# A change to a kernel

A Trainium2 kernel in raw Bass. Each change is traced through the code before it is run; then its result is given, and at the end why.

## The inputs

The reference program's inputs, by name, type and shape:

~~~text
x: float32 [4, 512, 512]
fside_BxSxS_0: float32 [4, 512, 512]
cond_512: float32 [4, 128]
L0_cond_w: float32 [512]
L0_cond_u: float32 [512]
L0_ffn_rms_weight: float32 [512]
L0_ffn_router_w: float32 [512, 8]
L0_ffn_w_gate: float32 [8, 512, 256]
L0_ffn_w_up: float32 [8, 512, 256]
L0_ffn_w_down: float32 [8, 256, 512]
L0_ffn_sw_gate: float32 [512, 256]
L0_ffn_sw_up: float32 [512, 256]
L0_ffn_sw_down: float32 [256, 512]
L1_cond_w: float32 [512]
L1_cond_u: float32 [512]
L1_ffn_gate_w: float32 [32, 512]
L1_ffn_w1: float32 [32, 512, 352]
L1_ffn_w2: float32 [32, 352, 512]
L1_ffn_w3: float32 [32, 512, 352]
L1_ffn_sw1: float32 [512, 704]
L1_ffn_sw2: float32 [704, 512]
L1_ffn_sw3: float32 [512, 704]
~~~

## The kernel

This version passes the check below. Parts that the changes do not touch are left out, as marked.

~~~python
from contextlib import ExitStack
import concourse.bass as bass
from concourse import mybir
P = 128
T = 2048
D = 512
NT = T // P
ROWS = T + 512
CAP = 512
F32 = mybir.dt.float32
F16 = mybir.dt.float16
I32 = mybir.dt.int32
# ... lines 13 to 16 left out
XS = 8.0
WS = 64.0
UN = 1.0 / (XS * WS)
E30 = 10686474581524.463
EXPERTS = (8, 32)
TOPK = (2, 6)
INNER = (256, 352)
NKS = (2, 3)
# ... lines 25 to 30 stand in the diff
    if n < R0:
        return "shared", 0, n
    if n < S1:
        return "routed", 0, n - R0
    if n < R1:
# ... lines 36 to 38 left out
    what, l, j = kind(n)
# ... lines 40 to 42 left out
def xslot(n):
    what, l, j = kind(n)
    if l == 0:
        return n
    return S1 + j // 2 if what == "shared" else 71 + j
# ... lines 48 to 54 stand in the diff
        for c in range(3):
            out.append((0, e, c * 1024, 1024, e * 3072 + c * 1024, "pool" if 3 <= len(out) < 15 or len(out) % 2 else "dve"))
# ... lines 57 to 70 stand in the diff
def gate_step(i):
    return min(i + 5, 15) if i < 12 else 16
def stages():
    done = dict(load=0, hi=0, lo=0)
    def loads(n, upto):
        for _ in range(n):
# ... lines 77 to 80 left out
    def splits(n, low=True):
        for _ in range(n):
# ... lines 83 to 91 left out
    def weights(n, upto):
        for _ in range(n):
            yield from loads(2, upto)
            yield from splits(1)
            yield from loads(2, upto)
# ... lines 97 to 325 left out
        yield from splits(1, low=False)
# ... lines 327 to 465 left out
    for j in range(3):
        yield "gather", R1 + j
    yield from shared(31, "gu")
    yield from shared(29, "down")
# ... lines 470 to 501 stand in the diff
    for n in range(NBLK):
        o, _, last = finished(n)
        if last:
            how = "add" if n >= R1 or n < R0 else "store"
            had[how, o % 4] = had.get((how, o % 4), 0) + 1
            out.append((how, had[how, o % 4]))
    return out
OUT = outputs()
def build(nc, xtok, fT, cst, svec, cond, rout, gatew, W0, W1, Y1):
    with ExitStack() as ctx:
        ctx.enter_context(nc.allow_low_precision(reason="sums of at most 16 ones are exact in float16"))
        def sb(name, shape, dt=F32):
            return ctx.enter_context(nc.sbuf_tensor(name, shape, dt))
        def sem(name):
            return ctx.enter_context(nc.semaphore(name))
        X = [nc.dram_tensor(f"xrows{l}", [ROWS, D + 32 * l], F32, kind="Internal").ap() for l in range(2)]
# ... lines 518 to 522 left out
        psG = [[ctx.enter_context(nc.psum_tensor(f"psG{a}{c}", [P, 512], F32)) for c in range(2)] for a in range(2)]
        psX = ctx.enter_context(nc.psum_tensor("psX", [P, 512], F32))
        psH = ctx.enter_context(nc.psum_tensor("psH", [P, 512], F32))
        psO = [ctx.enter_context(nc.psum_tensor(f"psO{a}", [P, 512], F32)) for a in range(2)]
# ... lines 527 to 541 left out
        Whi = sb("Whi", [P, 9 * 3072], F16)
        Wlo = sb("Wlo", [P, 9 * 3072], F16)
# ... lines 544 to 548 left out
        FD = [sb(f"wkFD{i}", [P, 512]) for i in range(2)]
        FN = [sb(f"wkFN{i}", [P, 512]) for i in range(2)]
        RT = [sb(f"RT{i}", [P, 4, 512]) for i in range(2)]
# ... lines 552 to 558 stand in the diff
        X1 = [K[0], K[1], EU[0], EU[1], EK, EKV]
        PK = [[FD[0], FN[0]], [FD[1], FN[1]]]
        WSL = sb("WSL", [P, 8])
        H32 = [sb(f"H32{i}", [P, 384]) for i in range(2)]
        HSall = sb("HS", [P, 1536], F16)
# ... lines 564 to 574 left out
        OH = sb("OH", [P, 4 * 6 * 32])
# ... lines 576 to 590 left out
        le = sb("le", [P, 39, 8], F16)
        pos1 = le[:, :, :].rearrange("p j e -> p (j e)")[:, 0:256].bitcast(F32)
        wk0 = sb("wk0", [P, NT, 2])
# ... lines 594 to 602 stand in the diff
        d_x = [sem(f"d_x{i}") for i in range(6)]
        d_y = [sem(f"d_y{i}") for i in range(6)]
        d_pick = [sem(f"d_pick{i}") for i in range(2)]
        d_first = sem("d_first")
# ... lines 607 to 612 stand in the diff
        d_base = [sem(f"d_base{i}") for i in range(2)]
        d_back = [sem(f"d_back{i}") for i in range(8)]
        d_store = [sem(f"d_store{i}") for i in range(4)]
        d_add = [sem(f"d_add{i}") for i in range(4)]
        s_zero, s_c16, s_cs0, s_cs1, s_dec, s_one, s_gain, s_exw, s_half, s_rms, s_rw = (sem(n) for n in (
            "s_zero", "s_c16", "s_cs0", "s_cs1", "s_dec", "s_one", "s_gain", "s_exw", "s_half", "s_rms", "s_rw"))
        (k_ekr, k_eu, k_min, k_ekv, k_fd, k_fn, k_gd, k_gn, k_sd, k_sn, k_den, k_euv, k_num, k_rec, k_out,
         k_turned, k_rt) = (sem(n) for n in (
             "k_ekr", "k_eu", "k_min", "k_ekv", "k_fd", "k_fn", "k_gd", "k_gn", "k_sd", "k_sn", "k_den", "k_euv",
             "k_num", "k_rec", "k_out", "k_turned", "k_rt"))
        f_part, f_x1, f_tanh, f_gate, f_sq, f_var, f_pow, f_turned, f_ht, f_hi, f_lo, f_lgm, f_lg = (sem(n) for n in (
            "f_part", "f_x1", "f_tanh", "f_gate", "f_sq", "f_var", "f_pow", "f_turned", "f_ht", "f_hi", "f_lo", "f_lgm", "f_lg"))
        r_sub, r_ex, r_et, r_mask, r_wd, r_red, r_pos, r_posr, r_hot, r_tab, r_idx, r_cnt, r_cni, r_exp, r_wk, r_sl = (
            sem(n) for n in ("r_sub", "r_ex", "r_et", "r_mask", "r_wd", "r_red", "r_pos", "r_posr", "r_hot", "r_tab",
                             "r_idx", "r_cnt", "r_cni", "r_exp", "r_wk", "r_sl"))
        v_link = sem("v_link")
        w_scl, w_hi, w_lov, w_lop = (sem(n) for n in ("w_scl", "w_hi", "w_lov", "w_lop"))
# ... lines 630 to 635 stand in the diff
        def unit(n):
            l, b = BATCHES[n // 4]
            return l, b, n % 4
        def tile(f):
            return divmod(f, NT)
        def low(k):
            who, count = low_count(k)
            return (w_lov if who == "dve" else w_lop), count
        def last_pieces(n):
            what, l, j = kind(n)
            if l == 0:
                ks = range(3) if what == "shared" else range(3, 27)
            else:
                m = j % 2 if what == "shared" else 2 + j // 4
                ks = range(27 + 4 * m, 31 + 4 * m)
            return sorted({PIECES[k][5]: k for k in ks}.values())
        def staged(k):
            l, e, c0, cw, at, who = PIECES[k]
            if k in AHEAD:
                m = AHEAD.index(k)
                to = AHEAD_AT[m // 2]
                return (Whi, Wlo)[m % 2][:, to:to + 2 * cw].bitcast(F32), d_ahead[m], 16
            m = RING.index(k)
            return ST[m % 2][:, 0:cw], d_w[m % 2], 16 * (m // 2 + 1)
# ... lines 660 to 666 left out
        def bank(o):
            return 0 if S1 <= o < 71 else o % 2
# ... lines 669 to 672 left out
        def landed(eng, o):
            how, count = OUT[o]
            eng.wait_ge((d_store if how == "store" else d_add)[o % 4], 16 * count)
        def place_of(z):
            if z < 11:
                return XSp[(z + 2) % 4][:, :, :].rearrange("p x c -> p (x c)")
            if z == 11:
# ... lines 680 to 696 stand in the diff
            else:
                x_there(eng, z)
        def x_free(eng, z):
            if z < S1:
                eng.wait_ge(b_gu, z + 1)
# ... lines 702 to 708 stand in the diff
            return psX if n < KX else psG[0][1]
        def f_bank(f):
            return psG[0][1] if f < 11 or f in (12, 14) else psX
        def f_room(f):
            return OT[:, 0:512] if f in (11, 13, 15) else HT32[:, :]
        def hs(n):
            l = kind(n)[1]
            return HS[l][n % 3 if l == 0 else n % 2]
        def h_bank(n):
            return psX if R0 - 1 <= n < S1 and n % 2 else psH
        def h_free(eng, n):
# ... lines 720 to 725 stand in the diff
            return 4 * i // 16 * 4 + 4 if l == 0 else (24 + i // 4 * 4 + 4 if i < 8 else 32)
        block = ctx.enter_context(nc.Block())
        @block.sync
        def _(eng):
            def setup(_):
                for dst, src in ((C[:, :], cst), (sv[:, :], svec), (cnd[:, :, :], cond),
                                 (rw[0][:, :, :], rout), (rw[1][:, :, :], gatew)):
                    S.dma_start(dst, src).then_inc(d_const, 16)
            def dummies(_):
                eng.wait_ge(s_zero, 1)
                for k in range(4):
                    rows = slice(T + P * k, T + P * k + P)
                    for dst, w in ((X[0], D), (X[1], D + 32), (Y1, D)):
                        S.dma_start(dst[rows, :], zero[:, 0:w]).then_inc(d_zero, 16)
            def first(g):
                S.dma_start(Y0[g * 256:g * 256 + 256, :], xtok[g * 256:g * 256 + 256, :]).then_inc(d_first, 16)
            def k_load(n):
# ... lines 743 to 746 left out
                S.dma_start(K[n % 2][:, :], fT[c * P:c * P + P, b * 512:b * 512 + 512]).then_inc(d_k[n % 2], 16)
            def k_store(bb):
                b = BATCHES[bb][1]
                eng.wait_ge(k_rt, 4 * bb + 4)
                S.dma_start(BASE[(b - 2) * 512:(b - 1) * 512, :].rearrange("(q p) c -> p q c", p=P),
                            RT[b % 2][:, :, :]).then_inc(d_base[b % 2], 16)
            def k_back(i):
                eng.wait_ge(f_gate, NT + i - 8 + 1)
                eng.wait_ge(k_rt, 32)
                S.dma_start(RT[i // 4 % 2][:, i % 4, :], BASE[(i - 8) * P:(i - 7) * P, :]).then_inc(d_back[i - 8], 16)
            def x_load(f):
                if f >= 6:
                    eng.wait_ge(f_turned, f - 5)
                    eng.wait_ge(f_lo, f - 5)
                if f == 4:
                    eng.wait_ge(d_zero, 16 * 12)
                S.dma_start(XR[f % 6], xtok[f * P:f * P + P, :]).then_inc(d_x[f % 6], 16)
            def y_load(i):
# ... lines 765 to 770 left out
                S.dma_start(X1[i % 6][:, :], Y0[i * P:i * P + P, :]).then_inc(d_y[i % 6], 16)
            def row(f):
                l, i = tile(f)
                eng.wait_ge(f_lo, f + 1)
                S.dma_start(X[l][i * P:i * P + P, 0:D],
                            place_of(i if l == 0 else S1 + i).bitcast(F32)).then_inc(d_row[f % 6], 16)
            def x_turn(z):
# ... lines 778 to 792 stand in the diff
                    return
                eng.wait_ge(r_wd, b + 1)
                S.dma_start(X[1][b * 512:b * 512 + 512, D:D + 32].rearrange("(q p) e -> p q e", p=P),
                            Wd[b % 2][:, :, :]).then_inc(d_gatew[b % 2], 16)
            def w_load(k):
                l, e, c0, cw, at, who = PIECES[k]
                if k not in AHEAD and k >= 2:
                    eng.wait_ge(*low(RING[RING.index(k) - 2]))
                if k in AHEAD and l == 1:
                    eng.wait_ge(b_down, R0 + {24576: 0, 0: NT, 3072: 2 * NT}[AHEAD_AT[AHEAD.index(k) // 2]])
                at, there, count = staged(k)
                S.dma_start(at, WD[l][e][:, c0:c0 + cw]).then_inc(there, 16)
            def down(n):
                what, l, j = kind(n)
                o, first, last = finished(n)
                if what == "shared" and l == 1 and last:
                    i = j // 2
                    eng.wait_ge(b_outv, shared_of(o))
                    S.dma_start(Y[l][i * P:i * P + P, :], OB[o % 4][:, :]).then_inc(d_store[o % 4], 16)
                if what == "routed" and l == 0:
                    eng.wait_ge(b_outa, routed_of(o))
                    S.dma_start(SL[j * P:j * P + P, :], OB[o % 4][:, :]).then_inc(d_store[o % 4], 16)
            def end(_):
                for k in range(4):
                    eng.wait_ge(d_add[k], 16 * max(c for o, (w, c) in enumerate(OUT) if w == "add" and o % 4 == k))
# ... lines 818 to 825 left out
        def _(eng):
            def k_mul(n):
# ... lines 828 to 830 left out
                G.tensor_tensor(EKV[:, :], EK[:, :], K[n % 2][:, :], ALU.mult).then_inc(k_ekv, 1)
            def k_num_(n):
# ... lines 833 to 836 left out
                G.tensor_tensor(FN[n % 2][:, :], FN[n % 2][:, :], EU[n % 2][:, :], ALU.add).then_inc(k_num, 1)
            def f_var_(f):
# ... lines 839 to 841 left out
                G.tensor_tensor(sm[:, f, 2:3], sm[:, f, 1:2], half[:, :], ALU.pow).then_inc(f_pow, 1)
            def w_lo(k):
# ... lines 844 to 854 stand in the diff
                    for f in range(NT * l + 10, NT * l + 16):
                        eng.wait_ge(d_row[f % 6], 16 * rows_stored(f))
# ... lines 857 to 878 stand in the diff
                if what == "shared" and l == 0:
                    eng.wait_ge(b_out0, n + 1)
                    eng.wait_ge(d_first, 16 * (j // 2 + 1))
                    G.dma_start(Y0[j * P:j * P + P, :], OB[o % 4][:, :], accum_op=ALU.add).then_inc(d_add[o % 4], 16)
                if what == "shared" or l == 0:
                    return
                eng.wait_ge(b_outa, routed_of(o))
# ... lines 886 to 888 left out
                G.indirect_dma_start(
                    out=Y1[:, :], out_offset=bass.IndirectOffsetOnAxis(ap=idx[1][:, j:j + 1], axis=0),
                    in_=OB[o % 4][:, :], in_offset=None, compute_op=ALU.add).then_inc(d_add[o % 4], 16)
            def pick(i):
# ... lines 893 to 899 left out
                for k in range(2):
                    G.indirect_dma_start(
                        out=PK[i % 2][k][:, :], out_offset=None, in_=SL[:, :],
                        in_offset=bass.IndirectOffsetOnAxis(ap=sl0[:, 2 * i + k:2 * i + k + 1], axis=0)
# ... lines 904 to 909 left out
        def _(eng):
# ... lines 911 to 928 left out
            def k_fwd(n):
                l, b, c = unit(n)
                gain = dcg[:, l, c, b:b + 1]
# ... lines 932 to 966 left out
            def f_sq_(f):
# ... lines 968 to 970 left out
                A.activation(squares[:, 0:512], XR[f % 6], ACT.Square, accum_out=sm[:, f, 0:1]).then_inc(f_sq, 1)
            def f_hi_(f):
# ... lines 973 to 985 left out
                A.activation(place_of(z)[:, 0:512], XR[f % 6], ACT.Copy,
                             scale=sm[:, f, 2:3] if l == 0 else XS).then_inc(f_hi, 1)
            def f_turn(f):
                eng.wait_ge(f_turned, f + 1)
                if f >= 1:
                    eng.wait_ge(f_lgm, f - 1 if 11 <= f < NT else f)
                A.copy(f_room(f), f_bank(f)[:, :]).then_inc(f_ht, 1)
            def r_top(g):
# ... lines 994 to 996 left out
                A.activation(ex[:, :, 0:E], ex[:, :, 0:E], ACT.Exp).then_inc(r_ex, 1)
                if l == 0:
                    A.activation(et[:, :, 0:K_], et[:, :, 0:K_], ACT.Exp).then_inc(r_et, 1)
            def w_hi_(k):
                l, e, c0, cw, at, who = PIECES[k]
                st, there, count = staged(k)
                hi = Whi[:, at:at + cw]
                eng.wait_ge(there, count)
# ... lines 1005 to 1011 stand in the diff
                    for j in AHEAD[4:6] + AHEAD[8:]:
                        eng.wait_ge(*low(j))
                if spare(k) is not None:
                    eng.wait_ge(b_down, spare(k) + 1)
# ... lines 1016 to 1022 left out
                else:
                    op = A.activation(st if who == "pool" else hi, st, ACT.Copy, scale=WS)
                if who == "pool":
                    op.then_inc(w_scl, 1)
                    eng.wait_ge(w_scl, low_count(k)[1])
                    A.copy(hi, st).then_inc(w_hi, 1)
                else:
# ... lines 1030 to 1037 stand in the diff
                eng.wait_ge(b_gu, n + 1)
                if n >= 2:
                    eng.wait_ge(b_ht, n - 1)
                A.activation(H32[a][:, 0:F], psG[a][0][:, 0:F], ACT.Tanh, scale=0.5 * UN).then_inc(b_tanh, 1)
            def h_turn(n):
# ... lines 1043 to 1045 left out
                if l == 0:
                    if n >= 3:
                        eng.wait_ge(b_down, n - 2)
                    A.activation(hs(n)[:, 0, 0:w], bank_[:, 0:w], ACT.Copy, scale=-1.0).then_inc(b_hshi, 1)
# ... lines 1050 to 1055 stand in the diff
                A.activation(hs(n)[:, 1, 0:w], h_bank(n)[:, 0:w], ACT.Copy, scale=-1.0).then_inc(b_hslo, 1)
            def down(n):
                what, l, j = kind(n)
# ... lines 1059 to 1061 left out
                eng.wait_ge(b_down, n + 1)
                if o >= 4:
                    landed(eng, o - 4)
                if what == "shared":
                    A.activation(OB[o % 4][:, :], psO[bank(o)][:, :], ACT.Copy, scale=UN).then_inc(b_out0, 1)
                    return
                scale = UN
                if l == 1:
                    eng.wait_ge(b_wsl, j + 1)
                    scale = WSL[:, n % 8:n % 8 + 1]
# ... lines 1072 to 1078 stand in the diff
        @block.vector
        def _(eng):
            links = [0]
            def after(op):
                links[0] += 1
                op.then_inc(v_link, 1)
                eng.wait_ge(v_link, links[0])
            def setup(_):
# ... lines 1087 to 1093 left out
                V.tensor_scalar(rmsw[:, :], sv[:, 16:20], WS, None, ALU.mult).then_inc(s_rms, 1)
# ... lines 1095 to 1097 left out
                V.tensor_reduce(cs[:, 0, 0:4], cnd[:, :, :], AX_X, ALU.add).then_inc(s_cs0, 1)
# ... lines 1099 to 1182 left out
            def f_lo_(f):
                l, i = tile(f)
                z = f if l == 0 else S1 + i
                at = place_of(z)
# ... lines 1187 to 1287 left out
            def split_slot(ks):
# ... lines 1289 to 1291 left out
                after(V.scalar_tensor_tensor(out=qa[:, ks], in0=gj[:, ks], scalar=-128.0, in1=gq[:, ks],
                                             op0=ALU.mult, op1=ALU.add))
            def hots(h):
                A16, B16 = AB[h % 3]
                if h >= 3:
# ... lines 1297 to 1303 stand in the diff
                                bc(qa[:, n0:n0 + 4].unsqueeze(2), [P, 4, P]), ALU.is_equal)
                for r in range(4):
                    i, n = (4 * h + r) // TOPK[1], n0 + r
                    op = V.tensor_scalar(B16[:, r, 0:NB1], iota16[:, 0:NB1], ja[:, n:n + 1], tid[:, i:i + 1],
# ... lines 1308 to 1311 left out
            def rows(l, src, work):
                after(V.scalar_tensor_tensor(out=work, in0=src, scalar=0.0, in1=dconst[:, 0:src.shape[1]],
                                             op0=ALU.is_equal, op1=ALU.mult))
                V.scalar_tensor_tensor(out=idx[l][:, :], in0=src, scalar=-1.0, in1=work, op0=ALU.add,
                                       op1=ALU.add).then_inc(r_idx, 1)
# ... lines 1317 to 1331 left out
            def table0(_):
                psl = l_bank[0]
                eng.wait_ge(r_cnt, 1)
                V.tensor_scalar(cni[:, :], psl[:, 0:8], 127.0, None, ALU.add).then_inc(r_cni, 1)
# ... lines 1336 to 1348 left out
                V.tensor_tensor(B0, bc(iota16[:, 0:NB0].unsqueeze(1), [P, 32, NB0]),
                                bc(ja[:, :].unsqueeze(2), [P, 32, NB0]), ALU.is_equal).then_inc(r_hot, 1)
# ... lines 1351 to 1363 left out
            def w_lo(k):
                l, e, c0, cw, at, who = PIECES[k]
# ... lines 1366 to 1368 left out
                st = staged(k)[0]
                if l == 0 and c0 < 2048:
                    for h in range(2):
                        q, part = c0 // 512 + h, slice(at + h * 512, at + h * 512 + 512)
                        op = V.scalar_tensor_tensor(out=Wlo[:, part], in0=st[:, h * 512:h * 512 + 512],
# ... lines 1374 to 1389 stand in the diff
                g, u = (psG[a][0][:, 0:F], psG[a][0][:, F:2 * F]) if l == 0 else (psG[a][0][:, 0:F], psG[a][1][:, 0:F])
                H = H32[a][:, 0:F]
                eng.wait_ge(b_tanh, n + 1)
                V.scalar_tensor_tensor(out=H, in0=H, scalar=1.0, in1=g, op0=ALU.add, op1=ALU.mult).then_inc(b_sil, 1)
                eng.wait_ge(b_sil, n + 1)
                V.scalar_tensor_tensor(out=H, in0=H, scalar=(-0.5, 0.5)[l] * XS * UN * UN, in1=u, op0=ALU.mult,
                                       op1=ALU.mult).then_inc(b_h, 1)
            def h_turn(n):
# ... lines 1398 to 1401 left out
                V.tensor_tensor(hs(n)[:, 1, 0:w], psH[:, 0:w], hs(n)[:, 0, 0:w], ALU.subtract).then_inc(b_hslo, 1)
            def down(n):
# ... lines 1404 to 1407 left out
                eng.wait_ge(b_down, n + 1)
                landed(eng, o - 4)
                before = X1[j // 2 % 6]
                V.scalar_tensor_tensor(out=OB[o % 4][:, :], in0=psO[bank(o)][:, :], scalar=UN, in1=before[:, :],
                                       op0=ALU.mult, op1=ALU.add).then_inc(b_outv, 1)
# ... lines 1413 to 1419 stand in the diff
        @block.tensor
        def _(eng):
            columns = {}
# ... lines 1423 to 1440 left out
            def f_turn(f):
# ... lines 1442 to 1447 left out
                if f == NT:
                    eng.wait_ge(b_x, 1)
# ... lines 1450 to 1486 left out
            def hot_pe(h):
                if h == 0:
                    eng.wait_ge(b_outa, NB0)
# ... lines 1490 to 1495 left out
            def r_count(_):
                logits_free()
                eng.wait_ge(r_red, 4)
                M.matmul(l_bank[0][:, 0:8], ones16[:, :], macc[4][:, 0:8], start=True, stop=True).then_inc(r_cnt, 1)
            def table0(_):
                logits_free()
                eng.wait_ge(r_hot, 1)
                for n in range(32):
# ... lines 1504 to 1514 stand in the diff
                if count > 1:
                    eng.wait_ge(b_x, count - 1)
                for q in range(8):
                    op = M.transpose(psX[:, :].bitcast(F16)[:, q * P:q * P + P], place_of(z)[:, q * P:q * P + P],
                                     ident16[:, :])
                op.then_inc(b_turned, 1)
# ... lines 1521 to 1527 stand in the diff
                for k in last_pieces(n):
                    eng.wait_ge(*low(k))
                if n == R0:
# ... lines 1531 to 1536 left out
                    def w(half_, off, width):
                        return half_[:, bass.ds(r * 3072 + off, width)]
                else:
                    at = 8 * 3072 if l == 0 else place1(32 + j % 2 if what == "shared" else j // 4)
                    def w(half_, off, width):
                        return half_[:, at + off:at + off + width]
# ... lines 1543 to 1545 left out
                else:
                    outs = [(psG[a][0][:, 0:F], 0, F), (psG[a][1][:, 0:F], F, F)]
                for q in range(4):
                    off = q * 2 * F
                    for x, half_ in ((0, Whi), (0, Wlo), (1, Whi)):
                        first, last = q == 0 and x == 0 and half_ is Whi, q == 3 and x == 1
# ... lines 1552 to 1557 stand in the diff
                h_free(eng, n)
                if n == R0 - 1:
                    eng.wait_ge(f_ht, NT)
# ... lines 1561 to 1568 left out
            def h_low(n):
# ... lines 1570 to 1573 left out
                M.matmul(h_bank(n)[:, 0:w], ident16[:, :], hs(n)[:, 0, 0:w], start=False, stop=True,
                         skip_group_check=True).then_inc(b_sub, 1)
            def down(n):
# ... lines 1577 to 1583 stand in the diff
                        eng.wait_ge(r_idx, 2)
                    elif before >= 0 and (before < R0 or S1 <= before < 71):
                        if before < R0:
                            eng.wait_ge(b_out0, before + 1)
                        else:
# ... lines 1589 to 1605 stand in the diff
def kernel(**inputs):
    import numpy as np
    import concourse.bacc as bacc
    from concourse.bass_utils import run_bass_kernel_spmd
    f = {k: np.asarray(v) for k, v in inputs.items()}
# ... lines 1611 to 1619 left out
    def cols(v):
# ... lines 1621 to 1626 left out
    def pack(gate, up, downw, nk):
        e, _, F = gate.shape
        gu = np.concatenate([gate, up], axis=2).reshape(e, 4, 128, 2 * F).transpose(0, 2, 1, 3).reshape(e, 128, 8 * F)
# ... lines 1630 to 1632 left out
        return np.ascontiguousarray(np.concatenate([gu, dp], axis=2))
    W0 = pack(np.concatenate([f["L0_ffn_w_gate"], f["L0_ffn_sw_gate"][None]]),
              np.concatenate([f["L0_ffn_w_up"], f["L0_ffn_sw_up"][None]]),
              np.concatenate([f["L0_ffn_w_down"], f["L0_ffn_sw_down"][None]]), 2)
    def halves(a):
        return a.reshape(512, 2, 352).transpose(1, 0, 2)
# ... lines 1639 to 1644 stand in the diff
                    ("rout", rout), ("gatew", gatew), ("W0", W0), ("W1", W1)):
        arrays[name] = a
        args.append(nc.dram_tensor(name, list(a.shape), mybir.dt.from_np(a.dtype), kind="ExternalInput").ap())
    out = nc.dram_tensor("out", [ROWS, D], F32, kind="ExternalOutput").ap()
# ... lines 1649 to 1651 left out
~~~

## The check

Each version is built for the chip and then run in the instruction-level simulator with its race detector on. The run must end, and the outputs must be finite and agree with the reference within bounds. A version can fail by a data race, a semaphore race, a deadlock, NaN or inf, wrong values, a read of memory that it has not written, or a refusal by the build. The simulator fills memory that was never written with NaN and refuses most reads of bytes that still belong to an earlier tile. The race detector takes semaphore waits and drains, with what follows from them, as order. Queue order serves between TensorE's matmuls and transposes, except in the row-tile case below; on another engine it does not order a compute instruction's write after an earlier compute instruction's read, whatever the distance. It also counts as data races, when nothing orders them, two engines on one PSUM bank and 32-partition quadrant, reads included; two matmuls from different row tiles of one tiling mode into one bank and quadrant; and two Pool instructions in which different Q7 cores both read or both write the same 16 partitions, the cores being counted from each operand's start partition. A wait on an engine's compute instruction covers its earlier compute instructions. Most reads of SBUF or PSUM bytes last written under another tensor's name are refused, padding included.

## Change 1, to the kernel above

~~~diff
--- before.py
+++ after.py
@@ -25,6 +25,7 @@
 NB0, NB1 = 39, 128
 SLOTS1 = 6
 R0, S1, R1, NBLK = 16, 55, 87, 215
+PAIRS = NB1 // 2
 BATCHES = ((0, 0), (0, 1), (0, 2), (0, 3), (1, 2), (1, 3), (1, 0), (1, 1))
 KX = 16
 def kind(n):
@@ -48,7 +49,16 @@
 def by_pe(z):
     return z == S1 or z >= 71 and (z < 71 + 12 or (z - 71) % 2 == 1)
 def turns(z):
-    return sum(by_pe(y) for y in range(z + 1)), sum(not by_pe(y) for y in range(z % 4, z + 1, 4))
+    return (sum(by_pe(y) for y in range(z + 1)),
+            sum(not by_pe(y) for y in range(z + 1) if ring(y) == ring(z)))
+def ring(z):
+    return z % 4 if z < 71 else (z - 71) % 4
+def ring_before(z):
+    return max(y for y in range(z) if ring(y) == ring(z))
+def place1(e):
+    return e % SLOTS1 * 4608 if e < 32 else 18432 + (e - 32) * 4352
+def spread(u):
+    return u // 1024 * 1152 + u % 1024
 def pieces():
     out = []
     for e in (8, 0, 1, 2, 3, 4, 5, 6, 7):
@@ -57,14 +67,12 @@
     for m, e in enumerate([32, 33] + list(range(32))):
         for c in range(4):
             pool = 2 <= m < SLOTS1
-            out.append((1, e, c * 1088, 1088, (m + 4) % SLOTS1 * 4352 + c * 1088, "pool" if pool else "dve"))
+            out.append((1, e, c * 1088, 1088, place1(e) + c * (1152 if e < 32 else 1088), "pool" if pool else "dve"))
     return out
 PIECES = pieces()
 AHEAD = (17, 18, 19, 20, 27, 28, 29, 30, 33, 34)
 AHEAD_AT = (18432, 21504, 0, 24576, 3072)
 RING = [k for k in range(len(PIECES)) if k not in AHEAD]
-def place1(e):
-    return (e % SLOTS1 if e < 32 else e - 32 + 4) * 4352
 def low_count(k):
     who = PIECES[k][5]
     return who, sum(p[5] == who for p in PIECES[:k + 1])
@@ -470,32 +478,46 @@
     yield from shared(31, "h_turn")
     yield from shared(30, "down")
     yield from shared(31, "down")
-    def turn(n):
-        if n < NBLK:
-            yield ("turn" if by_pe(xslot(n)) else "x_turn"), xslot(n)
-    def ahead(n):
-        if n + 3 < NBLK:
-            yield "gather", n + 3
-        for m in (n + 1, n + 2):
-            if m < NBLK and by_pe(xslot(m)) == (m == n + 1):
-                yield from turn(m)
-        if n + 1 < NBLK:
-            yield "weight", n + 1
-    yield from turn(R1)
-    yield "weight", R1
-    for j in range(NB1 + 2):
-        n = R1 + j
-        yield from ahead(n)
-        if n < NBLK:
-            yield "gu_pe", n
-            yield "gu", n
-        if 0 <= j - 1 < NB1:
-            yield "h_turn", n - 1
-        if 0 <= j - 2 < NB1:
+    def turn(n, pe):
+        if n < NBLK and by_pe(xslot(n)) == pe:
+            yield ("turn" if pe else "x_turn"), xslot(n)
+    def pair_weights(p):
+        if p >= 2:
+            ready = 63 + 4 * ((2 * p - 6) // 4) if p >= 3 else 59
+            yield from weights(2 if p < 6 else 1, min(ready, len(PIECES)))
+    def tile_in(t, what):
+        if 0 <= t < 3 * PAIRS:
+            yield what, t
+    yield "gather", R1 + 3
+    for n in (R1, R1 + 1):
+        yield from turn(n, True)
+        yield "weight", n
+    yield "clear", 0
+    for p in range(PAIRS + 1):
+        n = R1 + 2 * p
+        for m in (n + 4, n + 5):
+            if m < NBLK:
+                yield "gather", m
+        yield from turn(n + 2, False)
+        yield from tile_in(3 * p, "f_gu")
+        yield from tile_in(3 * p - 1, "f_split")
+        yield from pair_weights(p)
+        yield from tile_in(3 * p + 1, "f_gu")
+        if p < PAIRS:
+            yield "f_split", 3 * p
+        yield from turn(n + 2, True)
+        yield from tile_in(3 * p + 2, "f_gu")
+        yield from turn(n + 3, True)
+        if p < PAIRS:
+            yield "f_split", 3 * p + 1
+        if p >= 1:
             yield "down", n - 2
-        if j >= 3:
-            ready = 63 + 4 * ((j - 5) // 4) if j >= 5 else 59
-            yield from weights(2 if j < 12 else 1, min(ready, len(PIECES)))
+        yield from pair_weights(p)
+        if p >= 1:
+            yield "down", n - 1
+        for m in (n + 2, n + 3):
+            if m < NBLK:
+                yield "weight", m
     yield "end", 0
 def outputs():
     had, out = {}, []
@@ -552,7 +574,8 @@
         HT32 = sb("HT32", [P, 512])
         cnd = HT32[:, :].rearrange("p (b k) -> p b k", b=4)
         sm = sb("sm", [P, NT, 4])
-        XSp = [sb(f"XSp{i}", [P, 2, 512], F16) for i in range(4)]
+        XSall = sb("XSp", [P, 4, 2, 512], F16)
+        XSp = [XSall[:, i, :, :] for i in range(4)]
         XG = [sb(f"XG{i}", [P, D + 32]) for i in range(3)]
         zero, squares = XG[0], XG[2]
         XR = [sb(f"XR{i}", [P, 512])[:, :] for i in range(4)] + [XG[i][:, 0:512] for i in range(2)]
@@ -594,9 +617,15 @@
         sl0 = sb("sl0", [P, 2 * NT], U32)
         A0 = RT[0][:, :, :].rearrange("p q c -> p (q c)").bitcast(F16).rearrange("p (n c) -> p n c", n=32)
         B0 = RT[1][:, 0:2, :].rearrange("p q c -> p (q c)").bitcast(F16)[:, 0:32 * NB0].rearrange("p (n j) -> p n j", n=32)
-        AB = [[W[:, at:at + 512].rearrange("p (r n) -> p r n", r=4) for W, at in pair]
-              for pair in (((Whi, 26112), (Whi, 26624)), ((Wlo, 26112), (Wlo, 26624)), ((Whi, 27136), (Wlo, 27136)))]
+        gaps = [Wlo[:, e * 4608:e * 4608 + 4608].rearrange("p (r n) -> p r n", r=4)[:, :, 1024:1152] for e in range(4)]
+        AB = [gaps[0:2], gaps[2:4], [W[:, 27136:27648].rearrange("p (r n) -> p r n", r=4) for W in (Whi, Wlo)]]
         idt = OT[:, 0:128]
+        XG1 = [XG[i][:, :] for i in range(3)] + [OH[:, 0:D + 32]]
+        FH = [RT[0][:, :, :].rearrange("p q c -> p (q c)")[:, i * 768:i * 768 + 768].rearrange("p (t c) -> p t c", t=3)
+              for i in range(2)]
+        FU = [RT[0][:, 3, i * 256:i * 256 + 256] for i in range(2)]
+        FS = [RT[1][:, :, :].rearrange("p q c -> p (q c)").bitcast(F16)[:, i * 1536:i * 1536 + 1536].rearrange(
+            "p (x t c) -> p x t c", x=2, t=3) for i in range(2)]
         idx = [sb("idx0", [P, 39], U32), posb[:, :].bitcast(U32)]
         d_const, d_zero = sem("d_const"), sem("d_zero")
         d_k = [sem(f"d_k{i}") for i in range(2)]
@@ -607,6 +636,7 @@
         d_w = [sem(f"d_w{i}") for i in range(2)]
         d_ahead = [sem(f"d_ahead{i}") for i in range(len(AHEAD))]
         d_g = [sem(f"d_g{i}") for i in range(3)]
+        d_g1 = [sem(f"d_g1{i}") for i in range(4)]
         d_t = [sem(f"d_t{i}") for i in range(4)]
         d_row = [sem(f"d_row{i}") for i in range(6)]
         d_gatew = [sem(f"d_gatew{i}") for i in range(2)]
@@ -630,6 +660,8 @@
         b_turned, b_x, b_wsl, b_gu, b_tanh, b_sil, b_h, b_ht, b_hshi, b_sub, b_hslo, b_down, b_out0, b_outv, b_outa = (sem(n) for n in (
             "b_turned", "b_x", "b_wsl", "b_gu", "b_tanh", "b_sil", "b_h", "b_ht", "b_hshi", "b_sub", "b_hslo",
             "b_down", "b_out0", "b_outv", "b_outa"))
+        b_clear, b_fgu, b_ftanh, b_flow, b_fsil, b_fh, b_fhi, b_flo = (sem(n) for n in (
+            "b_clear", "b_fgu", "b_ftanh", "b_flow", "b_fsil", "b_fh", "b_fhi", "b_flo"))
         V, A, G, S, M = nc.vector, nc.scalar, nc.gpsimd, nc.sync, nc.tensor
         def bc(ap, shape):
             return ap.to_broadcast(shape)
@@ -680,17 +712,24 @@
                 return RT[0][:, 3, :].bitcast(F16)
             if z < NT:
                 return RT[1][:, z - 12, :].bitcast(F16)
-            if S1 <= z < 71:
+            if z < S1:
+                return XG[(z - R0) % 3][:, 0:512].bitcast(F16)
+            if z < 71:
                 return XG[2][:, 0:512].bitcast(F16)
-            return XG[gathered(z) % 3][:, 0:512].bitcast(F16)
-        def gathered(z):
-            return z - R0 if z < S1 else z - 71 + NB0
+            return XG1[(z - 71) % 4][:, 0:512].bitcast(F16)
+        def gathered(eng, z):
+            if z < S1:
+                g = z - R0
+                eng.wait_ge(d_g[g % 3], 16 * (g // 3 + 1))
+            else:
+                j = z - 71
+                eng.wait_ge(d_g1[j % 4], 16 * (j // 4 + 1))
         def x_there(eng, z):
             pe, dma = turns(z)
             if by_pe(z):
                 eng.wait_ge(b_x, pe)
             else:
-                eng.wait_ge(d_t[z % 4], 16 * dma)
+                eng.wait_ge(d_t[ring(z)], 16 * dma)
         def x_read(eng, z):
             if by_pe(z):
                 eng.wait_ge(b_turned, turns(z)[0])
@@ -702,7 +741,7 @@
             elif z < 71:
                 eng.wait_ge(b_gu, S1 + 2 * (z - S1) + 2)
             else:
-                eng.wait_ge(b_gu, R1 + z - 71 + 1)
+                eng.wait_ge(b_fgu, 3 * ((z - 71) // 2) + 3)
         def rows_stored(f):
             return f // 6 + 1
         def k_bank(n):
@@ -720,6 +759,8 @@
             count = n - 1 if R0 - 1 <= n < S1 else n
             if count >= 1:
                 eng.wait_ge(b_hslo, count)
+        def f_psum(t):
+            return (psG[0][0], psG[0][1], psG[1][0], psG[1][1], psH)[t % 5]
         l_bank = [psG[1][1], psX]
         def k_ready(f):
             l, i = tile(f)
@@ -778,15 +819,14 @@
                 if z < NT or S1 <= z < 71:
                     eng.wait_ge(f_lo, z + 1 if z < NT else NT + z - S1 + 1)
                 else:
-                    g = gathered(z)
-                    eng.wait_ge(d_g[g % 3], 16 * (g // 3 + 1))
+                    gathered(eng, z)
                 if z >= 4:
-                    x_free(eng, z - 4)
+                    x_free(eng, ring_before(z))
                 if 2 <= z < 13:
                     eng.wait_ge(d_row[(z - 2) % 6], 16 * rows_stored(z - 2))
                     x_there(eng, z - 2)
-                S.dma_start_transpose(XSp[z % 4][:, :, :].rearrange("p x (q c) -> p (x q) c", q=4),
-                                      place_of(z)).then_inc(d_t[z % 4], 16)
+                S.dma_start_transpose(XSp[ring(z)][:, :, :].rearrange("p x (q c) -> p (x q) c", q=4),
+                                      place_of(z)).then_inc(d_t[ring(z)], 16)
             def r_wts(g):
                 b = g - 4
                 if b < 0:
@@ -844,11 +884,14 @@
                 l, e, c0, cw, at, who = PIECES[k]
                 if who == "pool":
                     eng.wait_ge(w_hi, k + 1)
-                    G.tensor_tensor(Wlo[:, at:at + cw], staged(k)[0], Whi[:, at:at + cw],
-                                    ALU.subtract).then_inc(w_lop, 1)
+                    st, w = staged(k)[0], 1024
+                    op = G.tensor_tensor(Wlo[:, at:at + w], st[:, 0:w], Whi[:, at:at + w], ALU.subtract)
+                    if l == 1:
+                        op = G.tensor_tensor(Whi[:, at + 1088:at + 1152], st[:, w:w + 64],
+                                             Whi[:, at + 1024:at + 1088], ALU.subtract)
+                    op.then_inc(w_lop, 1)
             def gather(n):
                 what, l, j = kind(n)
-                g = n - R0 if l == 0 else NB0 + j
                 if j == 0:
                     eng.wait_ge(r_idx, l + 1)
                     eng.wait_ge(d_zero, 16 * 12)
@@ -857,22 +900,27 @@
                     if l == 1:
                         for o in range(2):
                             eng.wait_ge(d_gatew[o], 16 * 2)
-                if g < 3:
-                    eng.wait_ge(f_turned, NT)
-                    eng.wait_ge(f_lo, NT)
-                    eng.wait_ge(f_sq, NT)
-                if NB0 <= g < NB0 + 3:
-                    eng.wait_ge(f_turned, 2 * NT)
-                    eng.wait_ge(f_lo, 2 * NT)
-                    x_there(eng, 70)
-                if g >= 3:
-                    x_read(eng, xslot(n - 3 if n >= R1 + 3 or l == 0 else S1 - 3 + j))
-                if g >= NB0 + 3:
-                    eng.wait_ge(b_wsl, g - NB0 - 2)
-                w = D + 32 * l
+                if l == 0:
+                    if j < 3:
+                        eng.wait_ge(f_turned, NT)
+                        eng.wait_ge(f_lo, NT)
+                        eng.wait_ge(f_sq, NT)
+                    else:
+                        x_read(eng, xslot(n - 3))
+                    to, there = XG[j % 3][:, 0:D], d_g[j % 3]
+                else:
+                    if j < 3:
+                        eng.wait_ge(f_turned, 2 * NT)
+                        eng.wait_ge(f_lo, 2 * NT)
+                        x_there(eng, 70)
+                        x_read(eng, xslot(S1 - 3 + j))
+                    if j >= 4:
+                        x_read(eng, xslot(n - 4))
+                        eng.wait_ge(b_wsl, j - 3)
+                    to, there = XG1[j % 4], d_g1[j % 4]
                 G.indirect_dma_start(
-                    out=XG[g % 3][:, 0:w], out_offset=None, in_=X[l][:, :],
-                    in_offset=bass.IndirectOffsetOnAxis(ap=idx[l][:, j:j + 1], axis=0)).then_inc(d_g[g % 3], 16)
+                    out=to, out_offset=None, in_=X[l][:, :],
+                    in_offset=bass.IndirectOffsetOnAxis(ap=idx[l][:, j:j + 1], axis=0)).then_inc(there, 16)
             def down(n):
                 what, l, j = kind(n)
                 o, first, last = finished(n)
@@ -1005,7 +1053,7 @@
                 if k == 21:
                     for j in AHEAD[2:4]:
                         eng.wait_ge(*low(j))
-                if k == 33:
+                if k == 32:
                     for j in AHEAD[6:8]:
                         eng.wait_ge(*low(j))
                 if k == 35:
@@ -1030,8 +1078,8 @@
                     op.then_inc(w_hi, 1)
             def turn(z):
                 eng.wait_ge(b_turned, turns(z)[0])
-                x_free(eng, z - 4)
-                A.copy(XSp[z % 4][:, :, :].rearrange("p x c -> p (x c)"), psX[:, :].bitcast(F16)).then_inc(b_x, 1)
+                x_free(eng, ring_before(z))
+                A.copy(XSp[ring(z)][:, :, :].rearrange("p x c -> p (x c)"), psX[:, :].bitcast(F16)).then_inc(b_x, 1)
             def gu(n):
                 l, a = kind(n)[1], n % 2
                 F = INNER[l]
@@ -1050,6 +1098,26 @@
                 else:
                     eng.wait_ge(b_down, max(n - 1, S1))
                     A.copy(hs(n)[:, 0, 0:w], bank_[:, 0:w]).then_inc(b_hshi, 1)
+            def f_gu(t):
+                p, c = divmod(t, 3)
+                rows = 96 if c == 2 else P
+                eng.wait_ge(b_fgu, t + 1)
+                if t == 0:
+                    eng.wait_ge(b_clear, 1)
+                if p >= 2:
+                    eng.wait_ge(b_flo, t - 5)
+                if c == 2:
+                    if p >= 2:
+                        eng.wait_ge(b_fh, t - 5)
+                    A.copy(FU[p % 2][0:64, :], f_psum(t)[64:128, 256:512]).then_inc(b_flow, 1)
+                A.activation(FH[p % 2][0:rows, c, :], f_psum(t)[0:rows, 0:256], ACT.Tanh,
+                             scale=0.5 * UN).then_inc(b_ftanh, 1)
+            def f_split(t):
+                p, c = divmod(t, 3)
+                eng.wait_ge(b_fh, t + 1)
+                if p >= 2:
+                    eng.wait_ge(b_down, R1 + 2 * p - 2)
+                A.copy(FS[p % 2][:, 0, c, :], FH[p % 2][:, c, :]).then_inc(b_fhi, 1)
             def h_low(n):
                 w = NKS[0] * P
                 eng.wait_ge(b_sub, n + 1)
@@ -1072,7 +1140,7 @@
                 A.activation(OB[o % 4][:, :], psO[bank(o)][:, :], ACT.Copy, scale=scale).then_inc(b_outa, 1)
             mine = dict(setup=setup, k_exp=k_exp, k_fwd=k_fwd, k_turn=k_turn, f_tanh=f_tanh_, f_sq=f_sq_,
                         f_hi=f_hi_, f_turn=f_turn, r_top=r_top, w_hi=w_hi_, turn=turn, gu=gu, h_turn=h_turn,
-                        h_low=h_low, down=down)
+                        f_gu=f_gu, f_split=f_split, h_low=h_low, down=down)
             for what, n in stages():
                 if what in mine:
                     mine[what](n)
@@ -1297,7 +1365,7 @@
                     eng.wait_ge(r_tab, 1 + h - 2)
                 else:
                     eng.wait_ge(b_down, S1)
-                    for j in AHEAD[6:8]:
+                    for j in AHEAD[4:]:
                         eng.wait_ge(*low(j))
                 n0 = 4 * h % 24
                 V.tensor_tensor(A16, bc(iota16[:, :].unsqueeze(1), [P, 4, P]),
@@ -1374,16 +1442,49 @@
                                                     scalar=rmsw[:, q:q + 1], in1=Whi[:, part], op0=ALU.mult,
                                                     op1=ALU.subtract)
                 else:
-                    op = V.scalar_tensor_tensor(out=Wlo[:, at:at + cw], in0=st, scalar=WS,
-                                                in1=Whi[:, at:at + cw], op0=ALU.mult, op1=ALU.subtract)
+                    w = 1024 if l == 1 and e < 32 else cw
+                    op = V.scalar_tensor_tensor(out=Wlo[:, at:at + w], in0=st[:, 0:w], scalar=WS,
+                                                in1=Whi[:, at:at + w], op0=ALU.mult, op1=ALU.subtract)
+                    if w < cw:
+                        op = V.scalar_tensor_tensor(out=Whi[:, at + 1088:at + 1152], in0=st[:, w:cw], scalar=WS,
+                                                    in1=Whi[:, at + 1024:at + 1088], op0=ALU.mult, op1=ALU.subtract)
                 op.then_inc(w_lov, 1)
             def weight(n):
                 j = n - R1
-                g, e = NB0 + j, j // 4
-                eng.wait_ge(d_g[g % 3], 16 * (g // 3 + 1))
+                e = j // 4
+                gathered(eng, 71 + j)
                 if j >= 8:
-                    eng.wait_ge(b_outa, g - 7)
-                V.tensor_copy(WSL[:, n % 8:n % 8 + 1], XG[g % 3][:, D + e:D + e + 1]).then_inc(b_wsl, 1)
+                    eng.wait_ge(b_outa, NB0 + j - 7)
+                V.tensor_copy(WSL[:, n % 8:n % 8 + 1], XG1[j % 4][:, D + e:D + e + 1]).then_inc(b_wsl, 1)
+            def clear(_):
+                for i in range(2):
+                    op = V.memset(FH[i][:, 2, :], 0.0)
+                op.then_inc(b_clear, 1)
+            def f_gu(t):
+                p, c = divmod(t, 3)
+                rows = 96 if c == 2 else P
+                H, ps, gain = FH[p % 2][:, c, :], f_psum(t), 0.5 * XS * UN * UN
+                eng.wait_ge(b_ftanh, t + 1)
+                V.scalar_tensor_tensor(out=H[0:rows, :], in0=H[0:rows, :], scalar=1.0, in1=ps[0:rows, 0:256],
+                                       op0=ALU.add, op1=ALU.mult).then_inc(b_fsil, 1)
+                if c < 2:
+                    eng.wait_ge(b_fsil, t + 1)
+                    V.scalar_tensor_tensor(out=H, in0=H, scalar=gain, in1=ps[:, 256:512], op0=ALU.mult,
+                                           op1=ALU.mult).then_inc(b_fh, 1)
+                    return
+                U = FU[p % 2][0:64, :]
+                eng.wait_ge(b_flow, p + 1)
+                after(V.tensor_tensor(U, U, ps[0:64, 256:512], ALU.add))
+                eng.wait_ge(b_fsil, t + 1)
+                V.scalar_tensor_tensor(out=H[64:96, :], in0=H[64:96, :], scalar=gain, in1=ps[96:128, 0:256],
+                                       op0=ALU.mult, op1=ALU.mult)
+                V.scalar_tensor_tensor(out=H[0:64, :], in0=H[0:64, :], scalar=gain, in1=U, op0=ALU.mult,
+                                       op1=ALU.mult).then_inc(b_fh, 1)
+            def f_split(t):
+                p, c = divmod(t, 3)
+                eng.wait_ge(b_fhi, t + 1)
+                V.tensor_tensor(FS[p % 2][:, 1, c, :], FH[p % 2][:, c, :], FS[p % 2][:, 0, c, :],
+                                ALU.subtract).then_inc(b_flo, 1)
             def gu(n):
                 l, a = kind(n)[1], n % 2
                 F = INNER[l]
@@ -1413,7 +1514,7 @@
             mine = dict(setup=setup, k_min=k_min_, k_fwd=k_fwd, k_bwd=k_bwd, k_den=k_den_, k_rec=k_rec_,
                         k_out=k_out_, x_sum=x_sum, gate=gate, f_var=f_var_, f_lo=f_lo_, logit=logit, r_top=r_top, r_red=r_red_, r_mask=r_mask_,
                         r_wts=r_wts, r_copy=r_copy, r_slot=r_slot, r_place=r_place, hot=hot, places0=places0, table0=table0, table1=table1, w_lo=w_lo, weight=weight, gu=gu,
-                        h_turn=h_turn, down=down)
+                        clear=clear, f_gu=f_gu, f_split=f_split, h_turn=h_turn, down=down)
             for what, n in stages():
                 if what in mine:
                     mine[what](n)
@@ -1504,11 +1605,11 @@
                     op = M.matmul(l_bank[0][:, 0:NB0], A0[:, n, :], B0[:, n, :], start=(n == 0), stop=(n == 31))
                 op.then_inc(r_tab, 1)
             def turn(z):
-                g, count = gathered(z), turns(z)[0]
+                count = turns(z)[0]
                 if z == S1:
                     eng.wait_ge(f_lo, NT + 1)
                 else:
-                    eng.wait_ge(d_g[g % 3], 16 * (g // 3 + 1))
+                    gathered(eng, z)
                 if z in (S1, 71):
                     logits_free()
                     eng.wait_ge(s_c16, 1)
@@ -1521,7 +1622,7 @@
             def gu_pe(n):
                 what, l, j = kind(n)
                 F, a = INNER[l], n % 2
-                hx = XSp[xslot(n) % 4]
+                hx = XSp[ring(xslot(n))]
                 x_there(eng, xslot(n))
                 if n >= 2:
                     eng.wait_ge(b_h, n - 1)
@@ -1552,6 +1653,40 @@
                         for o, c, nn in outs:
                             op = M.matmul(o, hx[:, x, q * P:q * P + P], w(half_, off + c, nn), start=first, stop=last)
                 op.then_inc(b_gu, 1)
+            def f_gu(t):
+                p, c = divmod(t, 3)
+                n = R1 + 2 * p
+                ps, s, at = f_psum(t), ring(xslot(n)), place1(p // 2)
+                if c == 0:
+                    for h in range(2):
+                        x_there(eng, xslot(n + h))
+                    for k in last_pieces(n):
+                        eng.wait_ge(*low(k))
+                if t == 0:
+                    eng.wait_ge(b_h, R1)
+                if t == 4:
+                    eng.wait_ge(b_hslo, R1)
+                if t >= 5:
+                    eng.wait_ge(b_fh, t - 4)
+                def x(which, q):
+                    return XSall[:, s:s + 2, which, q * P:q * P + P]
+                def sums(cols):
+                    return ps[:, cols:cols + 256].rearrange("p (b c) -> p b c", b=2)
+                for half_, off in ((0, (0, 128, 256)[c]), (1, (384, 512)[c] if c < 2 else None)):
+                    if off is None:
+                        break
+                    for q in range(4):
+                        to = at + spread(q * 640 + off)
+                        for which, W in ((0, Whi), (1, Whi), (0, Wlo)):
+                            op = M.matmul(sums(half_ * 256), W[:, to:to + P], x(which, q),
+                                          start=(q == 0 and which == 0 and W is Whi), stop=(q == 3 and W is Wlo))
+                if c == 2:
+                    for q in range(4):
+                        to = at + q * 1152 + 1024
+                        for which in range(2):
+                            op = M.matmul(sums(256), Whi[:, to:to + P], x(which, q),
+                                          start=(q == 0 and which == 0), stop=(q == 3 and which == 1))
+                op.then_inc(b_fgu, 1)
             def h_turn(n):
                 a, bank_ = n % 2, h_bank(n)
                 eng.wait_ge(b_h, n + 1)
@@ -1577,7 +1712,10 @@
                 what, l, j = kind(n)
                 NK = NKS[l]
                 o, first, last = finished(n)
-                eng.wait_ge(b_hslo, n + 1)
+                if n < R1:
+                    eng.wait_ge(b_hslo, n + 1)
+                else:
+                    eng.wait_ge(b_flo, 3 * (j // 2) + 3)
                 if first:
                     before = o - 1 if S1 < o < 71 or o == S1 else o - 2
                     if o == 71:
@@ -1589,17 +1727,25 @@
                             eng.wait_ge(b_outv, shared_of(before))
                     elif before >= 0:
                         eng.wait_ge(b_outa, routed_of(before))
-                off0 = 8 * INNER[l]
+                off0 = 8 * INNER[l] if n < R1 else 2560
+                def h(x, q):
+                    if n >= R1:
+                        return FS[j // 2 % 2][:, x, q, j % 2 * P:j % 2 * P + P]
+                    return hs(n)[:, x, q * P:q * P + P]
+                def w(half_, off):
+                    if n >= R1:
+                        to = place1(j // 4) + spread(off)
+                        return half_[:, to:to + 512]
+                    return columns[n](half_, off, 512)
                 for q in range(NK):
                     for x, half_ in ((0, Whi), (0, Wlo), (1, Whi)):
-                        op = M.matmul(psO[bank(o)][:, :], hs(n)[:, x, q * P:q * P + P],
-                                      columns[n](half_, off0 + q * 512, 512),
+                        op = M.matmul(psO[bank(o)][:, :], h(x, q), w(half_, off0 + q * 512),
                                       start=(q == 0 and x == 0 and half_ is Whi and first),
                                       stop=(q == NK - 1 and x == 1 and last))
                 op.then_inc(b_down, 1)
             mine = dict(k_turn=k_turn, f_turn=f_turn, logit=logit, r_pos=r_pos_, hot_pe=hot_pe, r_count=r_count,
                         table0=table0,
-                        turn=turn, gu_pe=gu_pe, h_turn=h_turn, h_low=h_low, down=down)
+                        turn=turn, gu_pe=gu_pe, f_gu=f_gu, h_turn=h_turn, h_low=h_low, down=down)
             for what, n in stages():
                 if what in mine:
                     mine[what](n)
@@ -1639,6 +1785,10 @@
     W1 = pack(np.concatenate([f["L1_ffn_w1"], halves(f["L1_ffn_sw1"])]),
               np.concatenate([f["L1_ffn_w3"], halves(f["L1_ffn_sw3"])]),
               np.concatenate([f["L1_ffn_w2"], f["L1_ffn_sw2"].reshape(2, 352, 512)]), 3)
+    order = np.concatenate([np.arange(352), np.arange(672, 704), np.arange(352, 608)])
+    gu = W1[0:32, :, 0:2816].reshape(32, 128, 4, 704)
+    main = np.concatenate([gu[:, :, :, order].reshape(32, 128, 2560), W1[0:32, :, 2816:]], axis=2)
+    W1[0:32] = np.concatenate([main.reshape(32, 128, 4, 1024), gu[:, :, :, 608:672]], axis=3).reshape(32, 128, 4352)
     nc = bacc.Bacc("TRN2", target_bir_lowering=False, num_devices=1)
     arrays, args = {}, []
     for name, a in (("x", x), ("fT", fT), ("cst", cst), ("svec", svec), ("cond", cond),
~~~

### Trace

**Step 1. Hunks in order, no judgement.**
- Adds `PAIRS` = 64, `ring`, `ring_before`, `place1` and `spread`. `turns` now counts per ring. Routed layer-1 pieces move to a 4608-column slot, 1152 apart.
- `stages`: the routed layer-1 tail runs by pairs, three `f_gu` tiles each, plus `f_split`, `clear` and `pair_weights`.
- SBUF: `XSall` replaces four tensors. `AB` moves into gaps of `Wlo` and 27136:27648. `XG1` adds `OH`. `FH` and `FU` lie in `RT[0]`, `FS` in `RT[1]`. Semaphores: four `d_g1` and eight `b_*`.
- - `place_of`, `gathered`, `x_there` and `x_turn` use rings; `x_free` counts `b_fgu` from slot 71 on; `f_psum` rotates five banks.
- Pool: `w_lo` splits in two, and `gather` uses four slots for layer 1.
- Scalar: k==33 becomes 32; `turn`, `f_gu`, `f_split`.
- Vector: `hots` waits on `AHEAD[4:]`; `w_lo`, `weight`, `clear`, `f_gu`, `f_split`.
- - Tensor: `turn`, `gu_pe`, `f_gu`, `down`. Host: `W1` is permuted.

**Step 2. Weight layout.** `order` gives gate 0..351, up 320..351, up 0..255, so 640 columns per q. Four times 640 plus 1536 is 4096, which is 4*1024; 64 extras make 4352. Extras are source columns 608..671, up 256..319. For q=3, off=512: 2432 maps to 2*1152+384, 128 wide, inside a chunk. Down offsets 2560, 3072, 3584 map to 2816, 3456, 3968, each 512 wide and inside a chunk. The extra block is hi at +1024 and lo at +1088 in `Whi`, so one matmul yields hi products on partitions 0:64 and lo products on 64:128. The maths agrees.

**Step 3. Tile c=2.** Rows 0:96 are gate 256..351; rows 96:128 are up 320..351. `H[64:96]` takes `ps[96:128, 0:256]`, up 320..351: right. `H[0:64]` takes `U`, the hi sum plus the copied lo sum. Each VectorE instruction has one PSUM input at most, and the two-SBUF-input one starts both at partition 0. Rows 96:128 of `FH` are zeroed by `clear`, and scalar waits `b_clear` at t=0. `f_split` copies zeros there, so no unwritten bytes are read.

**Step 4. PSUM groups.** Two groups share a bank in columns 0:256 and 256:512. The Trainium skill's PSUM page says `first_mm` clears bits over the bank, not data. The first group has finished before the second starts, so its sums stay. Is the bank read by two engines at once? Scalar's `FU` copy precedes its tanh, and vector starts after `b_ftanh >= t+1`, so no. Reuse: t=5 waits `b_fh >= 1`, and t=191 waits 187, the count of tile 186. First uses: t=0 waits `b_h >= R1`, covering `psG`; t=4 waits `b_hslo >= R1`, covering `psH`.

**Step 5. FH, FU, FS reuse.** At p=2, t=6: scalar waits `b_flo >= 1`, set after both readers of tile 0. t=8 waits `b_fh >= 3` for `FU[0]`. `f_split(6)` waits `b_down >= R1+2`, the end of pair 0. At p=63: `b_down >= R1+124`, pair 61. `FH` floats 0:1536, `FU` 1536:2048, `FS` 3072 of 4096 halves: disjoint. `A0` was read by matmuls under `r_tab`, which `hots` waits on in vector before `clear`.

**Step 6. X rings.** j=0 has ring 0 and `ring_before` 68; j=1 has 69; j=3 has ring 3, before it 67. Later ones are j-4. `x_free` for j=2p-2 waits `b_fgu >= 3p`, already issued when `turn(n+2)` comes. From j=12 even slots use DMA and odd slots PE; `s` is 0 or 2, so `s:s+2` is the pair. The last `d_t` counts cannot be met early, since a later transpose waits for the consumer.

**Step 7. Gathers.** j=4 waits the transpose read of j=0 and `b_wsl >= 1`. For j=3 there is no wait: is `OH` free? Gather j=0, earlier on the same queue, waited `r_idx >= 2`, which covers vector's earlier work. The `OH` users are left out; nothing printed puts one after that increment. The new destinations are 544 wide, matching `X[1]`.

**Step 8. Weight slots.** Shared expert 33 spans 22784:27136. k=32 spans 23872:24960 and meets the staging at 24576, so the wait moved to 32 is needed and present. k=35 waits the staging at 0 and 3072. Expert 4 reaches 23040, over 256 columns of expert 33. The printed `ready` value of 59 is first used at p=2, after scalar has passed `b_fgu >= 7`, hence after all shared matmuls, if those pieces were not split sooner. Expert 6: `ready` = 63 at p=3; pair 1's downs are issued at p=2. The pattern holds, since expert e ends at iteration 2e+2 and its successor opens at 2e+3. The lines of `spare` are left out.

**Step 9. Can `hots(0)` stall on vector's own later work?** It waits the lows of 33 and 34, which vector itself makes. From z = 59 on `x_turn(z)` needs `x_free(z-4)`, that is, shared blocks that read expert 33. So those splits likely precede routing. The gaps at 1024:1152 of each chunk in `Wlo` are written by no later `w_lo`, whose width is 1024, and read by no weight matmul. `AB[2]` starts at 27136, where expert 33 ends.

**Step 10. Supply of pieces.** No weights run before p=2, and expert 1 is needed there, so 43 pieces must be split before. That count stands in omitted lines; the limit of 59 together with experts 0..3 in slots below 18432 suggests 51. From p=6 on it is 2 `weights` calls a pair against 4 pieces per two pairs, which keeps up.

**Step 11. Engine order.** In iteration p PE runs tiles 3p and 3p+1, turn (up to p = 4), tile 3p+2, turn (up to p = 62), two downs (from p = 1). `down(n-2)` waits `b_flo >= 3p`, from `f_split(3p-1)` near the start of the iteration. PE `turn(n+3)` waits scalar's `turn(n+2)`, which lies behind `f_split(3p)`, needing `b_fh >= 3p+1` and older downs. `weight(j)` waits `b_outa` of j-8. No cycle shows. The p=64 trip issues only tile-191 `f_split` and the last downs.

**Step 12. Weighing.** No printed line shows a fault. The riskiest new access is the j=3 gather into `OH`, closed by the `r_idx` wait ahead of it on Pool; next is expert 4 over the first 256 columns of shared 33, closed by `b_fgu` and `b_down`. The remaining doubt lies in the omitted piece counts, `spare` and `OH` users. The forecast is that the version will pass.

Verdict before the run: it passes the check (chance of passing: 77 in 100).

### Result

The version passed the check. It also gave the right result on a Trainium2 chip.

## Why change 1 passed

A near version deadlocked:

~~~text
DeadlockException: Deadlock detected!
simulate(): machine quiescent with 13 timeline(s) still parked — deadlock:
  Core 0: PL is stuck at I-2002 (EventSemaphore, just before kernel.py:921): d_t0 (Sem138) is 288 and must be >= 304. Everything found on this core that adds to it has run; SP I-741 (DmaTransposeAnt, kernel.py:828) is the last in program order.
  Core 0: PE is stuck at I-18551 (EventSemaphore, just before kernel.py:1681): d_t0 (Sem138) is 288 and must be >= 304. Everything found on this core that adds to it has run; SP I-741 (DmaTransposeAnt, kernel.py:828) is the last in program order.
[cut]
~~~

From that version to this one:

~~~diff
--- before.py
+++ after.py
@@ -827,5 +827,5 @@
                     x_there(eng, z - 2)
                 S.dma_start_transpose(XSp[ring(z)][:, :, :].rearrange("p x (q c) -> p (x q) c", q=4),
-                                      place_of(z)).then_inc(d_t[z % 4], 16)
+                                      place_of(z)).then_inc(d_t[ring(z)], 16)
             def r_wts(g):
                 b = g - 4
~~~

One place where the change could break is the naming of the transpose semaphores. `ring(z)` is `z % 4` below slot 71 and `(z - 71) % 4` from there on, and `x_there` waits on `d_t[ring(z)]` for the count that `turns(z)` takes over the same ring. The increment must name the same index, and `place_of(z)).then_inc(d_t[ring(z)], 16)` does.

The near version increments `d_t[z % 4]`. Up to slot 70 the two agree: ring 0 holds slots 0, 4, ..., 68, eighteen DMA transposes, so `d_t0` reaches 288. Slots 71 to 82 go through TensorE. Slot 83 (j = 12) is the next DMA transpose, on ring 0, and its count of 19 asks for 304. Its increment goes to `d_t[3]`, since 83 % 4 is 3. Later even j add to `d_t[1]` or `d_t[3]`, so nothing can raise `d_t0`.

The message shows this: 288 where 304 is needed, with every adder run. The PE wait is likely `x_there(eng, xslot(n + h))` at t = 18, and the Pool wait likely `x_read(eng, xslot(n - 4))` in the gather for j = 16. The rule, that a wait needs enough increments on its own semaphore, comes from code and message.

The trace in hindsight. The forecast was right. Step 6 came nearest: it ran the rings and found that even slots use DMA from j = 12. But it never quoted the `then_inc` of `x_turn` or compared its index with the wait, which is the one line the near version breaks.

At least two statements are inexact, and neither of these changes the forecast. Step 11 says that PE `turn(n+3)` waits scalar's `turn(n+2)`; that holds only up to p = 4. From p = 5 slot n+2 goes by DMA, and the wait `b_x, count - 1` is for scalar's turn of n+1, from the iteration before. Step 1 lists `place1` as added, but it existed before and is moved and rewritten.

Steps 7, 8 and 10 rested on left-out lines: the `OH` users, `spare` and the piece counts; the 51 of step 10 was a guess. Step 9 compared `AB[2]` with expert 33 only; expert 5's slot, 23040 to 27648, also covers it and was not examined there. The simulator pass settles these doubts for the checker. The chip run gave the right result, which by itself proves no ordering.

To carry over. When a change renumbers ring slots with an offset, compare the index in each increment with the index in its wait and in the count function, at the first slot past the switch that uses that semaphore.
